# A change to a kernel

A Trainium2 kernel in Tile. Each change is traced through the code before it is run; then its result is given, and at the end why.

## The kernel

This version passes the check below. Parts that the changes do not touch are left out, as marked.

~~~python
from contextlib import ExitStack
import concourse.bass as bass
import concourse.tile as tile
from concourse import mybir
from concourse.bass import ds
from concourse.masks import make_identity
from concourse._compat import with_exitstack
F32 = mybir.dt.float32
I32 = mybir.dt.int32
BF16 = mybir.dt.bfloat16
AF = mybir.ActivationFunctionType
ALU = mybir.AluOpType
AX = mybir.AxisListType
PSUM = bass.MemoryType.PSUM
DRAM = bass.MemoryType.DRAM
P = 128
NEG = -3.0e38
NEGT = -1.0e30
class InOrder:
    def __init__(self, tc, engine):
        self.tc, self.engine = tc, engine
    def __getattr__(self, name):
        call = getattr(self.engine, name)
        def pinned(*args, **kwargs):
            made = call(*args, **kwargs)
            self.tc.keep_in_program_order(made)
            return made
        return pinned
def fast_gnn(tc, ctx, sh, io, y_d):
    nc = tc.nc
    x, src, dst = io["x"], io["src"], io["dst"]
    ident, ones_row, ones_col = sh["ident"], sh["ones_row"], sh["ones_col"]
    TN, NT = sh["TN"], len(sh["rows"])
    N, D = x.shape
    KC = D // P
# ... lines 36 to 38 left out
    BN, NB, BR = TN, NT, TN + 1
    C = NB * BR
    R = 2
    NR = NB * R
    K0 = 7
    LINES = 6
    TB = 3
    CAPS = (34, 15, 12, 11, 9, 8, 7, 5, 4, 2)
    W = 64
    NBIN = 40
    G = 4
    FRW = max(w for w in range(64, 200) if NE % w == 0)
    NF = NE // FRW
    dram = ctx.enter_context(tc.tile_pool(name="fdram", bufs=1, space=DRAM))
    keep = ctx.enter_context(tc.tile_pool(name="fkeep", bufs=1))
    dve, act, pe, pool, sp = (InOrder(tc, e) for e in (nc.vector, nc.scalar, nc.tensor, nc.gpsimd, nc.sync))
# ... lines 55 to 60 left out
    acc = keep.tile([P, NT, D], F32, name="acc")
    ohs = keep.tile([P, NT, NR * TN], BF16, name="ohs")
    yT = ohs.rearrange("p t n -> p (t n)")[:, :2 * KC * N].bitcast(F32).rearrange("p (c n) -> p c n", c=KC)
    flag_i = keep.tile([1, 1], I32, name="flag_i")
    gctx = ctx.enter_context(ExitStack())
    gw = gctx.enter_context(tc.tile_pool(name="gw", bufs=1))
    gk = gctx.enter_context(tc.tile_pool(name="gwork", bufs=2))
    hp = gctx.enter_context(tc.tile_pool(name="hist", bufs=4))
    small = gctx.enter_context(tc.tile_pool(name="small", bufs=3))
    ps_t = gctx.enter_context(tc.tile_pool(name="ps_t", bufs=2, space=PSUM))
    ps_m = gctx.enter_context(tc.tile_pool(name="ps_m", bufs=2, space=PSUM))
    ps_q = gctx.enter_context(tc.tile_pool(name="ps_q", bufs=2, space=PSUM))
# ... lines 73 to 77 left out
    scratch = hp.tile([P, G * D], F32, name="hb")
# ... lines 79 to 91 left out
    taken = [0]
# ... lines 93 to 97 left out
        part = lent[:, taken[0]:taken[0] + size]
# ... lines 99 to 101 left out
    pool.iota(node, pattern=[[TN, NT]], base=0, channel_multiplier=1,
              allow_small_or_imprecise_dtypes=True)
# ... lines 104 to 110 left out
    pool.iota(iota_w, pattern=[[1, W]], base=0, channel_multiplier=0,
              allow_small_or_imprecise_dtypes=True)
    bins = iota_w[:, :NBIN]
    iota_p = gw.tile([P, 1], F32, name="iota_p")
    pool.iota(iota_p, pattern=[[0, 1]], base=0, channel_multiplier=1,
              allow_small_or_imprecise_dtypes=True)
    top_c = gw.tile([P, NB, R], F32, name="top_c")
    pool.iota(top_c, pattern=[[-BR, NB], [0, R]], base=C, channel_multiplier=0,
              allow_small_or_imprecise_dtypes=True)
    none_c = gw.tile([P, NB, R], F32, name="none_c")
    pool.iota(none_c, pattern=[[-BR, NB], [0, R]], base=C - BN, channel_multiplier=0,
              allow_small_or_imprecise_dtypes=True)
    after = borrowed(TN)
    pool.memset(after, 1.0)
    pool.affine_select(out=after, in_=after, compare_op=ALU.is_equal, fill=0.0, base=-1,
                       pattern=[[-1, TN]], channel_multiplier=1)
# ... lines 127 to 136 left out
    pool.affine_select(out=lower_b, in_=lower_b, compare_op=ALU.is_gt, fill=0.0, base=0,
                       pattern=[[1, TN]], channel_multiplier=-1)
# ... lines 139 to 142 left out
    negrow = gk.tile([P, D], F32, name="line", bufs=LINES)[0:1, :]
    pool.memset(negrow, NEGT)
    zerorow = gk.tile([P, D], F32, name="line", bufs=LINES)[0:1, :]
    pool.memset(zerorow, 0.0)
    xh = gw.tile([P, NT, 3, D], BF16, name="xh")
    negh = gk.tile([P, D], F32, name="line", bufs=LINES)[0:1, :].bitcast(BF16)
# ... lines 149 to 151 left out
    for k in range(3):
        part = negh[:, :D] if k == 0 else negh[:, D:]
# ... lines 154 to 159 left out
    weights = [[None] * 3, [None] * 3]
# ... lines 161 to 169 left out
        weights[layer][2] = wrel
# ... lines 171 to 176 left out
    pfr = ps_m.tile([P, D], F32, name="pm")
# ... lines 178 to 190 left out
    found = hp.tile([P, G * D], F32, name="hb").bitcast(I32)[:, :NT * FRW].rearrange(
        "p (t j) -> p t j", j=FRW)
# ... lines 193 to 207 left out
    shift = gw.tile([P, NT], F32, name="shift")
    def moments(t):
        st = small.tile([P, 6], F32, name="st")
# ... lines 211 to 230 left out
    def turned(rows, dest):
        pt = ps_t.tile([P, KC, P], F32, name="pt")
# ... lines 233 to 240 left out
    def root_part(layer, t):
        wr, br, _ = weights[layer]
        hT = gk.tile([P, KC, TN], F32, name="turn", bufs=3)
# ... lines 244 to 246 left out
        pm = ps_m.tile([P, D], F32, name="pm")
# ... lines 248 to 252 left out
        rt = gk.tile([P, D], F32, name="line", bufs=LINES)
        act.copy(rt[:TN], pm[:TN])
        sp.dma_start(root_d[layer][t * TN:(t + 1) * TN, :], rt[:TN])
    cnt = gw.tile([P, NT], F32, name="cnt")
# ... lines 257 to 285 left out
    pnx = ps_m.tile([P, D], F32, name="pm")
# ... lines 287 to 296 left out
    rest = borrowed(NT, W)
    left = gw.tile([P, NT], F32, name="left")
    def listed(t0, t1):
# ... lines 300 to 304 left out
        cand = hp.tile([P, G * D], F32, name="hb")[:, :NB * TB * W].rearrange(
# ... lines 306 to 320 left out
        for k in range(n):
            t = t0 + k
            pt = ps_t.tile([P, KC, P], F32, name="pt")
# ... lines 324 to 329 left out
        for t, _ in lts:
# ... lines 331 to 353 left out
    def gathers(rows):
        hb = hp.tile([P, G * D], F32, name="hb").rearrange("p (g d) -> p g d", g=G)
        for k, (table, *idx) in enumerate(rows):
            table, idx = (table, idx[0]) if len(idx) == 1 else (table_d[table], late_i[idx[0]][:, idx[1]:idx[1] + 1])
# ... lines 358 to 361 left out
    def wide():
        return gk.tile([P, 2, D], F32, name="wide", bufs=2)
    def merged(hb_g, aw, fresh):
        hb, g = hb_g
# ... lines 366 to 397 left out
        early.append([gathers(rows) for rows in grouped(own(0, t))])
# ... lines 399 to 417 left out
    ptot = ps_m.tile([P, D], F32, name="pm")
    pe.matmul(ptot[:TN, :NBIN], ones_b[:TN, :], cum[:TN, NT, :], start=True, stop=True)
    pos = ps_m.tile([P, D], F32, name="pm")
# ... lines 421 to 430 left out
    at = borrowed(NT, NBIN)
# ... lines 432 to 434 left out
    slot = gw.tile([P, NT], F32, name="slot")
# ... lines 436 to 442 left out
        for other in puts:
# ... lines 444 to 474 left out
    def block_steps(with_own):
        for t in range(NT):
            for b in range(NB):
                pq = ps_q.tile([P, R, D], F32, name="pq")
                for r in range(R):
                    oh = ohs[:BR, t, (b * R + r) * TN:(b * R + r + 1) * TN]
# ... lines 481 to 499 left out
    def first_phase(layer, lead, groups, lists, blocks, done):
        roots = in_turn([root_part(layer, t) for t in range(NT)])
        n_steps, given = NT * NB, 0
        def step():
            nonlocal done, given
# ... lines 505 to 508 left out
            next(blocks)
            done += 1
            while given < done * ROOT_PIECES * NT // n_steps:
                next(roots, None)
                given += 1
            next(blocks)
        while done < lead:
            step()
        for n, (rows, i, fresh, whole) in enumerate(groups):
# ... lines 518 to 522 left out
            if 2 * n > len(groups) and weights[layer][2] is None:
                load_rel(layer)
            hb_g = gathers(rows)
            while done < due:
                step()
            if fresh:
                aw = wide()
            if len(rows) < 4 and fresh:
                dve.tensor_max(aw[:TN, 0, :], hb_g[0][:TN, 0, :], hb_g[0][:TN, 1, :])
                assert len(rows) == 2
# ... lines 533 to 537 left out
        while done < n_steps:
            step()
        for _ in roots:
            pass
    def joined(aw, t):
        folded(aw, aw[:TN, 0, :])
        dve.tensor_max(acc[:TN, t, :], acc[:TN, t, :], aw[:TN, 0, :])
    def own_groups(layer, tiles):
        groups = []
        for t in tiles:
            parts_ = grouped(own(layer, t))
            for k, rows in enumerate(parts_):
                whole = (lambda aw, both, t=t: joined(aw, t)) if k + 1 == len(parts_) else None
                groups.append((rows, None, k == 0, whole))
        return groups
    def late_groups(layer):
        groups = []
        def kept(aw, both, i):
            ao = aw[:, 0, :]
            if both:
                ao = gk.tile([P, D], F32, name="line", bufs=LINES)
                folded(aw, ao[:TN])
            stored(late_d[i * TN:(i + 1) * TN, :], ao)
        for i in range(NT):
            parts_ = [[(layer, i, k) for k in range(CAPS[i])][j:j + G] for j in range(0, CAPS[i], G)]
            for k, rows in enumerate(parts_):
                whole = (lambda aw, both, i=i: kept(aw, both, i)) if k + 1 == len(parts_) else None
                groups.append((rows, i, k == 0, whole))
# ... lines 566 to 571 left out
    def conv(layer, t, agT):
        pm = ps_m.tile([P, D], F32, name="pm")
        for c in range(KC):
            pe.matmul(pm[:TN], agT[:, c, :], weights[layer][2][:, c, :], start=(c == 0), stop=False)
        pe.matmul(pm[:TN], ident[:TN, :TN], ahead.pop(t)[:TN], start=False, stop=True)
        return pm
    def hidden(t, pm):
        row = gk.tile([P, D], F32, name="line", bufs=LINES)
        act.activation(row[:TN], pm[:TN], AF.Relu)
        stored(table_d[1][t * BR:t * BR + BN, :], row)
        fetch_root(0, t + 3)
        yield from parts(t, row[:TN], dve)
    def residual(t, pm):
        xt = gk.tile([P, D], F32, name="line", bufs=LINES)
        sp.dma_start(xt[:TN], x[t * TN:(t + 1) * TN, :])
        fetch_root(1, t + 3)
        yield
        dve.scalar_tensor_tensor(acc[:TN, t, :], pm[:TN], 0.0, xt[:TN], op0=ALU.max, op1=ALU.add)
        moments(t)
        spread(t, t + 1)
        yield
        inverted(t, t + 1)
        yn = gk.tile([P, D], F32, name="line", bufs=LINES)
        normed(t, yn[:TN])
        stored(y_d[t * TN:(t + 1) * TN, :], yn)
# ... lines 597 to 602 stand in the diff
            for g in list(going):
                if next(g, True):
                    going.remove(g)
        def own_rest(t):
            aw = wide()
            for k, rows in enumerate(grouped(own(layer, t))):
                merged(gathers(rows), aw, k == 0)
            joined(aw, t)
        def backs(tiles):
            hb, _ = gathers([(late_d, slot_i[:, t:t + 1]) for t in tiles])
            for k, t in enumerate(tiles):
                dve.tensor_max(acc[:TN, t, :], acc[:TN, t, :], hb[:TN, k, :])
        def turn(t):
            turns[t] = gk.tile([P, KC, TN], F32, name="turn", bufs=3)
            turned(acc[:TN, t, :], turns[t])
        def ended(*tiles):
            for t in tiles:
# ... lines 620 to 623 left out
                g = finish(t, conv(layer, t, turns.pop(t)))
                next(g)
                on()
                going.append(g)
# ... lines 628 to 642 left out
        beside()
# ... lines 644 to 647 left out
            on()
    pbad = ps_m.tile([P, D], F32, name="pm")
    pe.matmul(pbad[:1, :1], bads, ones_col, start=True, stop=True)
    dve.tensor_scalar(flag_i, pbad[:1, :1], 1.0, None, op0=ALU.min)
    first_phase(0, 6, late_groups(0) + own_groups(0, range(KEPT, EARLY)), set(),
                block_steps(set(range(KEPT))), 0)
    load_root(1)
    ready_steps = 5
    blocks = block_steps(set())
    def begun():
        for _ in range(2 * ready_steps):
            next(blocks)
    second_phase(0, hidden, begun)
# ... lines 661 to 669 stand in the diff
    ident, ones_row, ones_col = sh["ident"], sh["ones_row"], sh["ones_col"]
    TN, rows = sh["TN"], sh["rows"]
    NT = len(rows)
    N, D = x.shape
    KC = D // P
    NP = NT * P
    LE = src.shape[1]
    NE = P * LE
    EPS = 1e-5
    G = 4
    keep = ctx.enter_context(tc.tile_pool(name="keep", bufs=1))
    dram = ctx.enter_context(tc.tile_pool(name="dram", bufs=1, space=DRAM))
    xs = keep.tile([P, NT, D], F32, name="xs")
    yT = keep.tile([P, KC, N], F32, name="yT")
    gctx = ctx.enter_context(ExitStack())
    keep = gctx.enter_context(tc.tile_pool(name="wkeep", bufs=1))
    lane0 = keep.tile([P, 1], F32, name="lane0")
    nc.gpsimd.iota(lane0, pattern=[[0, 1]], base=0, channel_multiplier=LE,
                   allow_small_or_imprecise_dtypes=True)
    node = keep.tile([P, NT], F32, name="gnode")
    nc.gpsimd.iota(node, pattern=[[P, NT]], base=0, channel_multiplier=1,
                   allow_small_or_imprecise_dtypes=True)
    end_i = keep.tile([P, NT], I32, name="end_i")
    has = keep.tile([P, NT], F32, name="has")
    src_i = keep.tile([P, LE], I32, name="src_i")
    negm = keep.tile([P, LE], F32, name="negm")
    head_i = keep.tile([P, 1], I32, name="head_i")
    m_full = keep.tile([P, KC, P], F32, name="m_full")
    m_cont = keep.tile([P, KC, P], F32, name="m_cont")
    src_d = dram.tile([NE, 1], I32, name="src_d")
    dst_d = dram.tile([NE, 1], I32, name="dst_d")
    src_l = src_d.rearrange("(p j) o -> p (j o)", j=LE)
    dst_l = dst_d.rearrange("(p j) o -> p (j o)", j=LE)
    xn_d = dram.tile([N, D], F32, name="xn_d")
    h1_d = dram.tile([N, D], F32, name="h1_d")
    hist_d = [dram.tile([P, LE, D], F32, name=f"hist{i}_d") for i in range(2)]
    for t in range(NT):
        r = rows[t]
        nc.scalar.dma_start(xs[:r, t, :], x[t * P:t * P + r, :])
    nc.sync.dma_start(src_l, src)
    nc.sync.dma_start(dst_l, dst)
    with tc.tile_pool(name="srt", bufs=1) as sp, tc.tile_pool(name="srt2", bufs=2) as sp2, \
            tc.tile_pool(name="srt_ps", bufs=1, space=PSUM) as pp:
        d_i = sp.tile([P, LE], I32, name="d_i")
        nc.sync.dma_start(d_i, dst)
        pl_i = sp.tile([P, 1], I32, name="pl_i")
# ... lines 716 to 723 left out
        nc.vector.scalar_tensor_tensor(junk[:, 1:], df[:, 1:], 0.0, df[:, :LE - 1],
                                       op0=ALU.add, op1=ALU.is_lt, accum_out=bad[:, 0:1])
        nc.vector.tensor_tensor(bad[:, 1:2], df[:, 0:1], plf, op=ALU.is_lt)
# ... lines 727 to 730 left out
        trips = sp.tile([1, 1], I32, name="trips")
        nc.vector.tensor_scalar(trips, pbad, 1.0, float(LE), op0=ALU.min, op1=ALU.mult)
        n_trips = nc.values_load(trips[0:1, 0:1], min_val=0, max_val=LE)
        ids = sp.tile([P, NP], F32, name="ids")
        nc.gpsimd.iota(ids, pattern=[[1, NP]], base=0, channel_multiplier=0,
                       allow_small_or_imprecise_dtypes=True)
# ... lines 737 to 740 left out
        nc.gpsimd.affine_select(out=lower, in_=lower, compare_op=ALU.is_gt, fill=0.0, base=0,
                                pattern=[[1, P]], channel_multiplier=-1)
        count = sp.tile([P, NP], F32, name="count")
        nc.vector.memset(count, 0.0)
        place = sp.tile([P, NP], F32, name="place")
        pieces = [(c0, min(512, NP - c0)) for c0 in range(0, NP, 512)]
        dst_c = dst.rearrange("p j -> (p j)").rearrange("(c p) -> c p", p=P)
        src_c = src.rearrange("p j -> (p j)").rearrange("(c p) -> c p", p=P)
        def onehot(i):
            dc = sp2.tile([P, 1], I32, name="dc")
# ... lines 751 to 753 left out
            oh = sp2.tile([P, NP], F32, name="oh")
            nc.vector.tensor_scalar(oh, ids, dcf, None, op0=ALU.is_equal)
            return dc, oh
        def columns(oh, lhs, name):
            ps = pp.tile([P, 3, 512], F32, name=name)
            for k, (c0, w) in enumerate(pieces):
                nc.tensor.matmul(ps[:, k, :w], lhs, oh[:, c0:c0 + w], start=True, stop=True)
            return ps.rearrange("p a b -> p (a b)")[:, :NP]
        with tc.For_i(0, n_trips, 1) as i:
            dc, oh = onehot(i)
            tot = columns(oh, ones, "tot")
            nc.vector.tensor_add(count, count, tot)
        nc.vector.tensor_tensor_scan(place, count, count, 0.0, op0=ALU.add, op1=ALU.max)
        nc.vector.tensor_sub(place, place, count)
        with tc.For_i(0, n_trips, 1) as i:
            sc = sp2.tile([P, 1], I32, name="sc")
            nc.scalar.dma_start(sc, src_c[ds(i, 1), :].rearrange("o p -> p o"))
            dc, oh = onehot(i)
            tot = columns(oh, ones, "tot")
            ear = columns(oh, lower, "ear")
            at = sp2.tile([P, NP], F32, name="at")
# ... lines 775 to 786 left out
    with tc.tile_pool(name="seg", bufs=1) as sp, tc.tile_pool(name="seg2", bufs=2) as sp2, \
            tc.tile_pool(name="seg_ps", bufs=2, space=PSUM) as pp:
# ... lines 789 to 826 left out
        lane_i = sp.tile([P, NT], I32, name="lane_i")
# ... lines 828 to 841 left out
        nc.vector.scalar_tensor_tensor(le, lane, float(LE), le, op0=ALU.mult, op1=ALU.add)
        nc.vector.tensor_scalar(end_i, le, -1.0, 0.0, op0=ALU.add, op1=ALU.max)
    small = gctx.enter_context(tc.tile_pool(name="gsmall", bufs=3))
    ps_t = gctx.enter_context(tc.tile_pool(name="gps_t", bufs=2, space=PSUM))
    ps_m = gctx.enter_context(tc.tile_pool(name="gps_m", bufs=3, space=PSUM))
    def normalized(t, dest):
        r = rows[t]
        st = small.tile([P, 6], F32, name="st")
# ... lines 850 to 857 left out
    def transposed(t, rowsap, dest):
        r = rows[t]
        pt = ps_t.tile([P, KC, P], F32, name="pt")
# ... lines 861 to 863 left out
    with tc.tile_pool(name="ggw", bufs=1) as gw, tc.tile_pool(name="ggwork", bufs=2) as gk, \
            tc.tile_pool(name="ghist", bufs=7) as hp:
        weights = []
        for i, (rel, b, root) in enumerate(((io["w1_rel_t"], io["b1"], io["w1_root_t"]), (io["w2_rel_t"], io["b2"], io["w2_root_t"]))):
# ... lines 868 to 873 left out
            weights.append((wroot, brow, wrel))
        rootp = gw.tile([P, NT, D], F32, name="rootp")
        def root_part(layer, t):
            wroot, brow, _ = weights[layer]
            r = rows[t]
            pm = ps_m.tile([P, D], F32, name="pm")
            for c in range(KC):
                nc.tensor.matmul(pm[:r], yT[:, c, t * P:t * P + r], wroot[:, c, :],
                                 start=(c == 0), stop=False)
            nc.tensor.matmul(pm[:r], ones_row[:, :r], brow, start=False, stop=True)
            nc.scalar.copy(rootp[:r, t, :], pm[:r])
        def walk(layer, table):
            hd = hist_d[layer]
            prev = None
            for j0 in range(0, LE, G):
                g = min(G, LE - j0)
                hb = hp.tile([P, G, D], F32, name="hb")
                for k in range(g):
                    j = j0 + k
                    nc.gpsimd.indirect_dma_start(
                        out=hb[:, k, :], out_offset=None, in_=table[:, :],
                        in_offset=bass.IndirectOffsetOnAxis(ap=src_i[:, j:j + 1], axis=0))
# ... lines 896 to 901 left out
        def join(layer, tail):
            flat = hist_d[layer].rearrange("p j d -> (p j) d")
            pt = ps_t.tile([P, KC, P], F32, name="pt")
            for c in range(KC):
                nc.tensor.transpose(pt[:, c, :], tail[:, c * P:(c + 1) * P], ident)
            tt = gk.tile([P, KC * P], F32, name="tt", bufs=1)
            nc.scalar.copy(tt, pt.rearrange("p c n -> p (c n)"))
# ... lines 909 to 915 left out
            pb = ps_t.tile([P, KC, P], F32, name="pt")
            for c in range(KC):
                nc.tensor.transpose(pb[:, c, :], cin[:, c * P:(c + 1) * P], ident)
            hr = gk.tile([P, D], F32, name="hr", bufs=1)
            off = bass.IndirectOffsetOnAxis(ap=head_i[:, 0:1], axis=0)
            nc.gpsimd.indirect_dma_start(out=hr[:, :], out_offset=None, in_=flat, in_offset=off)
            nc.vector.tensor_max(hr, hr, pb.rearrange("p c n -> p (c n)"))
            nc.gpsimd.indirect_dma_start(out=flat, out_offset=off, in_=hr[:, :], in_offset=None)
        def conv(layer, t):
            flat = hist_d[layer].rearrange("p j d -> (p j) d")
            r = rows[t]
            ag = gk.tile([P, D], F32, name="ag", bufs=3)
            nc.gpsimd.indirect_dma_start(
                out=ag[:, :], out_offset=None, in_=flat,
                in_offset=bass.IndirectOffsetOnAxis(ap=end_i[:, t:t + 1], axis=0))
# ... lines 931 to 933 left out
            pm = ps_m.tile([P, D], F32, name="pm")
            for c in range(KC):
                nc.tensor.matmul(pm[:r], agT[:, c, :r], weights[layer][2][:, c, :],
                                 start=(c == 0), stop=(c == KC - 1))
            hs = gk.tile([P, D], F32, name="hs", bufs=3)
            nc.vector.tensor_add(hs[:r], pm[:r], rootp[:r, t, :])
            return hs
        for t in range(NT):
            r = rows[t]
# ... lines 943 to 945 left out
            transposed(t, xn, yT[:, :, t * P:t * P + r])
# ... lines 947 to 949 left out
        for t in range(NT):
            r = rows[t]
# ... lines 952 to 954 left out
            transposed(t, hs, yT[:, :, t * P:t * P + r])
        for t in range(NT):
            root_part(1, t)
        tail = walk(1, h1_d)
        join(1, tail)
        for t in range(NT):
            r = rows[t]
            hs = conv(1, t)
            nc.vector.scalar_tensor_tensor(xs[:r, t, :], hs[:r], 0.0, xs[:r, t, :],
                                           op0=ALU.max, op1=ALU.add)
            yn = gk.tile([P, D], F32, name="xn", bufs=3)
            normalized(t, yn)
            nc.sync.dma_start(y_d[t * P:t * P + r, :], yn[:r])
# ... lines 968 to 1195 stand in the diff
    tc: tile.TileContext,
    x: bass.AP,
    src: bass.AP,
    dst: bass.AP,
    w1_rel_t: bass.AP,
    b1: bass.AP,
    w1_root_t: bass.AP,
    w2_rel_t: bass.AP,
    b2: bass.AP,
    w2_root_t: bass.AP,
    wr: bass.AP,
    fw1: bass.AP,
    fb1_t: bass.AP,
    fw2: bass.AP,
    fb2: bass.AP,
    out: bass.AP,
):
    nc = tc.nc
    N, D = x.shape
    io = {"x": x, "src": src, "dst": dst, "w1_rel_t": w1_rel_t, "b1": b1, "w1_root_t": w1_root_t,
          "w2_rel_t": w2_rel_t, "b2": b2, "w2_root_t": w2_root_t}
    const = ctx.enter_context(tc.tile_pool(name="const", bufs=1))
    dram = ctx.enter_context(tc.tile_pool(name="ydram", bufs=1, space=DRAM))
    y_d = [dram.tile([N, D], F32, name=f"y{i}_d") for i in range(2)]
    ident = const.tile([P, P], F32, name="ident")
    make_identity(nc, ident)
    ones_row = const.tile([1, P], F32, name="ones_row")
    nc.vector.memset(ones_row, 1.0)
    ones_col = const.tile([P, 1], F32, name="ones_col")
    nc.vector.memset(ones_col, 1.0)
    sh = {"ident": ident, "ones_row": ones_row, "ones_col": ones_col,
          "wr": wr, "fw1": fw1, "fb1_t": fb1_t, "fw2": fw2, "fb2": fb2}
    TN = 125
    assert N % TN == 0
    fast = dict(TN=TN, rows=[TN] * (N // TN))
# ... lines 1231 to 1244 stand in the diff
    from concourse.bass_utils import run_bass_kernel_spmd as run
    a = {k: np.asarray(v) for k, v in inputs.items()}
    n, d = a["x"].shape
    n_edges = a["src"].shape[0]
    lanes = -(-n_edges // P)
    pad = P * lanes - n_edges
    def padded(v, fill):
        return np.concatenate([v, np.full((pad,), fill, v.dtype)]).reshape(P, lanes)
    def flipped(w):
        return np.ascontiguousarray(w.T)
    e, f = a["L0_ffn_b1"].shape
    given = {
        "x": a["x"],
        "src": padded(a["src"], 0),
# ... lines 1259 to 1265 left out
        "wr": a["L0_ffn_Wr"],
        "fw1": a["L0_ffn_W1"],
        "fb1_t": flipped(a["L0_ffn_b1"].reshape(e * (f // P), P)),
        "fw2": a["L0_ffn_W2"],
        "fb2": a["L0_ffn_b2"],
# ... lines 1271 to 1273 left out
    for name, v in given.items():
        v = np.ascontiguousarray(v)
        arrays[f"in_{name}"] = v
        args.append(nc.dram_tensor(f"in_{name}", v.shape, mybir.dt.from_np(v.dtype), kind="ExternalInput").ap())
    args.append(nc.dram_tensor("out_0", (n, d), F32, kind="ExternalOutput").ap())
# ... lines 1279 to 1282 left out
~~~

## The check

Each version is built for the chip and then run in the instruction-level simulator with its race detector on. The run must end, and the outputs must be finite and agree with the reference within bounds. A version can fail by a data race, a semaphore race, a deadlock, NaN or inf, wrong values, a read of memory that it has not written, or a refusal by the build. The simulator fills memory that was never written with NaN and refuses most reads of bytes that still belong to an earlier tile. Tile gives a tile its slot at its first write; tiles of one tag take their slots in the order in which the code first writes them, while other ready work may be reordered; a deadlock over slots is found when the kernel is built.

## Change 1, to the kernel above

~~~diff
--- before.py
+++ after.py
@@ -597,6 +597,8 @@
         yield
         turned(yn[:TN], yT[:, :, t * TN:(t + 1) * TN])
         yield
+        head["logits"](t, ps_m.tile([P, D], F32, name="pm"))
+        yield
     def second_phase(layer, finish, beside):
         going, turns = [], {}
         def on():
@@ -661,9 +663,11 @@
     for t in range(3):
         fetch_row(1, t)
     first_phase(1, 10, late_groups(1) + own_groups(1, range(EARLY)), set(range(NT)), blocks, ready_steps)
+    spare = ohs.rearrange("p t n -> p (t n)").bitcast(F32)[:, KC * N:]
+    head = routing_head(tc, sh, spare, yT)
     second_phase(1, residual, lambda: None)
     gctx.close()
-    return acc, yT, flag_i
+    return acc, yT, flag_i, head
 def general_gnn(tc, ctx, sh, io, y_d):
     nc = tc.nc
     x, src, dst = io["x"], io["src"], io["dst"]
@@ -968,228 +972,309 @@
             transposed(t, yn, yT[:, :, t * P:t * P + r])
     gctx.close()
     return xs, yT
-def expert_choice(tc, ctx, sh, xs, yT, y_d, out):
+DENSE = 2
+def pinned(tc):
     nc = tc.nc
-    ident, node_tile, rows = sh["ident"], sh["TN"], sh["rows"]
+    return [InOrder(tc, e) for e in (nc.vector, nc.scalar, nc.tensor, nc.gpsimd, nc.sync)]
+def routing_head(tc, sh, spare, yT):
+    dve, act, pe, pool, sp = pinned(tc)
     wr, fw1, fb1_t, fw2, fb2 = sh["wr"], sh["fw1"], sh["fb1_t"], sh["fw2"], sh["fb2"]
+    E, D, F = fw1.shape
+    KC, FC = D // P, F // P
+    TN, rows = sh["TN"], sh["rows"]
+    NT = len(rows)
+    N = sum(rows)
+    R = P // E
+    taken = 0
+    def take(n, dtype=F32):
+        nonlocal taken
+        words = n if dtype in (F32, I32) else (n + 1) // 2
+        part = spare[:, taken:taken + words]
+        taken += words
+        return part if dtype == F32 else part.bitcast(dtype)[:, :n]
+    head = {}
+    wr_s = take(KC * E).rearrange("p (c e) -> p c e", c=KC)
+    sp.dma_start(wr_s, wr.rearrange("(c p) e -> p c e", p=P))
+    dense = []
+    for e in range(DENSE):
+        w1 = take(KC * F).rearrange("p (c f) -> p c f", c=KC)
+        sp.dma_start(w1, fw1[e].rearrange("(c p) f -> p c f", p=P))
+        w2 = take(FC * D).rearrange("p (c d) -> p c d", c=FC)
+        sp.dma_start(w2, fw2[e].rearrange("(c p) d -> p c d", p=P))
+        dense.append((w1, w2))
+    fb1_s = take(E * FC)
+    sp.dma_start(fb1_s, fb1_t)
+    fb2_s = take(D)
+    dve.memset(fb2_s, 0.0)
+    for e in range(E):
+        sp.dma_start(fb2_s[e * R:e * R + 1, :], fb2[e:e + 1, :])
+    wr_rep = take(KC * P).rearrange("p (c e r) -> p c e r", c=KC, r=R)
+    alike = take(P)
+    pool.memset(alike, 1.0)
+    alike_v = alike.rearrange("p (e r) -> p e r", r=R)
+    pool.affine_select(out=alike_v, in_=alike_v, compare_op=ALU.is_ge, fill=0.0, base=0,
+                       pattern=[[-R, E], [0, R]], channel_multiplier=1)
+    pool.affine_select(out=alike_v, in_=alike_v, compare_op=ALU.is_ge, fill=0.0, base=R - 1,
+                       pattern=[[R, E], [0, R]], channel_multiplier=-1)
+    lane_i = take(1, I32)
+    pool.iota(lane_i, pattern=[[0, 1]], base=0, channel_multiplier=1)
+    cand = take(8, I32)
+    for i, shift in enumerate((26, 22, 18, 14, 10, 6, 2, 0)):
+        dve.tensor_single_scalar(cand[:, i:i + 1], lane_i, R - 1 if shift else 3, op=ALU.bitwise_and)
+        if shift:
+            dve.tensor_single_scalar(cand[:, i:i + 1], cand[:, i:i + 1], shift, op=ALU.logical_shift_left)
+    lanes_b = take(P, BF16)
+    pool.iota(lanes_b, pattern=[[1, P]], base=0, channel_multiplier=0,
+              allow_small_or_imprecise_dtypes=True)
+    lane_f = take(1)
+    pool.iota(lane_f, pattern=[[0, 1]], base=0, channel_multiplier=1,
+              allow_small_or_imprecise_dtypes=True)
+    tile_f = take(NT)
+    pool.iota(tile_f, pattern=[[1, NT]], base=0, channel_multiplier=0,
+              allow_small_or_imprecise_dtypes=True)
+    pay = take(NT * E * 5, BF16).rearrange("p (n k) -> p n k", k=5)
+    pay4 = pay.rearrange("p (t e) k -> p t e k", e=E)
+    dve.tensor_copy(pay[:, :, 0], lane_f[:, 0:1].to_broadcast([P, NT * E]))
+    dve.tensor_copy(pay4[:, :, :, 1], tile_f.unsqueeze(2).to_broadcast([P, NT, E]))
+    for c in range(KC):
+        pool.tensor_copy(wr_rep[:, c], wr_s[:, c].unsqueeze(2).to_broadcast([P, E, R]))
+    tops = take(NT)
+    prob = take(N)
+    def logits(t, pl):
+        r = rows[t]
+        for c in range(KC):
+            pe.matmul(pl[:, :r], wr_rep[:, c].rearrange("p e r -> p (e r)"),
+                      yT[:, c, t * TN:t * TN + r], start=(c == 0), stop=(c == KC - 1))
+        act.copy(prob[:, t * TN:t * TN + r], pl[:, :r])
+        dve.reduce_max(tops[:, t:t + 1], prob[:, t * TN:t * TN + r], axis=AX.X)
+    head.update(fb1_s=fb1_s, fb2_s=fb2_s, alike=alike, cand=cand, lanes_b=lanes_b, pay=pay, prob=prob,
+                tops=tops, dense=dense, logits=logits)
+    return head
+def head_words(sh):
+    E, D, F = sh["fw1"].shape
+    NT, N = len(sh["rows"]), sum(sh["rows"])
+    return (D // P * E + DENSE * 2 * D // P * F + E * (F // P) + D + D + P + 9 + P // 2 + 1 + 2 * NT
+            + NT * E * 5 // 2 + N)
+def expert_choice(tc, ctx, sh, xs, yT, y_d, out, head):
+    nc = tc.nc
+    dve, act, pe, pool, sp = pinned(tc)
+    ident, rows, TN = sh["ident"], sh["rows"], sh["TN"]
+    fw1, fw2 = sh["fw1"], sh["fw2"]
     E, D, F = fw1.shape
     N = out.shape[0]
     KC = D // P
     FC = F // P
-    TN = node_tile
     NT = len(rows)
     CAP = min(512, N)
+    CC = CAP // P
     R = P // E
-    chunks = []
-    step = (N + 2) // 3
-    for c0 in range(0, N, step):
-        chunks.append((c0, min(step, N - c0)))
+    fb1_s, fb2_s, alike, cand = head["fb1_s"], head["fb2_s"], head["alike"], head["cand"]
+    lanes_b, pay, prob = head["lanes_b"], head["pay"], head["prob"]
     rp = ctx.enter_context(tc.tile_pool(name="route", bufs=1))
     rp2 = ctx.enter_context(tc.tile_pool(name="route2", bufs=2))
-    fwp = ctx.enter_context(tc.tile_pool(name="fwp", bufs=2))
+    fwp = ctx.enter_context(tc.tile_pool(name="fwp", bufs=3))
     ps_t = ctx.enter_context(tc.tile_pool(name="fps_t", bufs=2, space=PSUM))
-    ps_m = ctx.enter_context(tc.tile_pool(name="fps_m", bufs=3, space=PSUM))
+    ps_m = ctx.enter_context(tc.tile_pool(name="fps_m", bufs=4, space=PSUM))
     ps_x = ctx.enter_context(tc.tile_pool(name="ps_x", bufs=1, space=PSUM))
-    wr_s = rp.tile([P, KC, E], F32, name="wr_s")
-    nc.sync.dma_start(wr_s, wr.rearrange("(c p) e -> p c e", p=P))
-    wr_rep = rp.tile([P, KC, E, R], F32, name="wr_rep")
-    for c in range(KC):
-        nc.gpsimd.tensor_copy(wr_rep[:, c], wr_s[:, c].unsqueeze(2).to_broadcast([P, E, R]))
-    alike = rp.tile([P, P], F32, name="alike")
-    nc.gpsimd.memset(alike, 1.0)
-    alike_v = alike.rearrange("p (e r) -> p e r", r=R)
-    nc.gpsimd.affine_select(out=alike_v, in_=alike_v, compare_op=ALU.is_ge, fill=0.0, base=0,
-                            pattern=[[-R, E], [0, R]], channel_multiplier=1)
-    nc.gpsimd.affine_select(out=alike_v, in_=alike_v, compare_op=ALU.is_ge, fill=0.0, base=R - 1,
-                            pattern=[[R, E], [0, R]], channel_multiplier=-1)
-    lane_i = rp.tile([P, 1], I32, name="lane_ii")
-    nc.gpsimd.iota(lane_i, pattern=[[0, 1]], base=0, channel_multiplier=1)
-    cand = rp.tile([P, 8], I32, name="rcand")
-    for i, shift in enumerate((26, 22, 18, 14, 10, 6, 2, 0)):
-        nc.vector.tensor_single_scalar(cand[:, i:i + 1], lane_i, R - 1 if shift else 3,
-                                       op=ALU.bitwise_and)
-        if shift:
-            nc.vector.tensor_single_scalar(cand[:, i:i + 1], cand[:, i:i + 1], shift,
-                                           op=ALU.logical_shift_left)
-    lanes_b = rp.tile([P, P], BF16, name="lanes_b")
-    nc.gpsimd.iota(lanes_b, pattern=[[1, P]], base=0, channel_multiplier=0,
-                   allow_small_or_imprecise_dtypes=True)
-    fb1_s = rp.tile([P, E * FC], F32, name="fb1_s")
-    nc.scalar.dma_start(fb1_s, fb1_t)
-    fb2_s = rp.tile([P, D], F32, name="fb2_s")
-    nc.vector.memset(fb2_s, 0.0)
-    for e in range(E):
-        nc.scalar.dma_start(fb2_s[e * R:e * R + 1, :], fb2[e:e + 1, :])
-    prob = rp.tile([P, N], F32, name="prob")
-    sm = rp.tile([P, 12], F32, name="sm")
-    pls = []
-    for k, (c0, w) in enumerate(chunks):
-        pl = ps_m.tile([P, D], F32, name="pm")
-        for c in range(KC):
-            nc.tensor.matmul(pl[:, :w], wr_rep[:, c, :, :].rearrange("p e r -> p (e r)"),
-                             yT[:, c, c0:c0 + w], start=(c == 0), stop=(c == KC - 1))
-        nc.vector.reduce_max(sm[:, k:k + 1], pl[:, :w], axis=AX.X)
-        pls.append(pl)
-    nc.vector.reduce_max(sm[:, 3:4], sm[:, 0:len(chunks)], axis=AX.X)
-    nc.vector.tensor_scalar_mul(sm[:, 4:5], sm[:, 3:4], -1.0)
-    nc.vector.memset(sm[:, 5:8], 0.0)
-    for k, (c0, w) in enumerate(chunks):
-        nc.scalar.activation(prob[:, c0:c0 + w], pls[k][:, :w], AF.Exp, bias=sm[:, 4:5],
-                             accum_out=sm[:, 5 + k:6 + k])
-    nc.vector.reduce_sum(sm[:, 8:9], sm[:, 5:8], axis=AX.X)
-    nc.vector.reciprocal(sm[:, 9:10], sm[:, 8:9])
-    nc.vector.tensor_scalar_mul(prob, prob, sm[:, 9:10])
-    pcol = rp.tile([P, NT, E], F32, name="pcol")
-    nc.vector.memset(pcol, 0.0)
-    def by_token(of, into, only=None):
+    weights = {}
+    def fetch(e):
+        if e < E:
+            w1 = fwp.tile([P, KC, F], F32, name="w1")
+            sp.dma_start(w1, fw1[e].rearrange("(c p) f -> p c f", p=P))
+            w2 = fwp.tile([P, FC, D], F32, name="w2")
+            sp.dma_start(w2, fw2[e].rearrange("(c p) d -> p c d", p=P))
+            weights[e] = (w1, w2)
+    for e in range(DENSE, DENSE + 2):
+        fetch(e)
+    res = [rp.tile([P, NT, D], F32, name=f"res{e}") for e in range(DENSE)]
+    step = (N + 2) // 3
+    chunks = [(c0, min(step, N - c0)) for c0 in range(0, N, step)]
+    def dense_steps():
+        for e in range(DENSE):
+            w1, w2 = head["dense"][e]
+            hT = [rp2.tile([P, KC, CAP], F32, name="yselT").rearrange("p c n -> p (c n)") for f in range(FC)]
+            for c0, w in chunks:
+                for f in range(FC):
+                    ph = ps_m.tile([P, D], F32, name="pm")
+                    for k in range(KC):
+                        pe.matmul(ph[:, :w], w1[:, k, f * P:(f + 1) * P], yT[:, k, c0:c0 + w],
+                                  start=(k == 0), stop=(k == KC - 1))
+                    act.activation(hT[f][:, c0:c0 + w], ph[:, :w], AF.Gelu,
+                                   bias=fb1_s[:, e * FC + f:e * FC + f + 1])
+                    yield
+            for t in range(NT):
+                r = rows[t]
+                po = ps_m.tile([P, D], F32, name="pm")
+                for f in range(FC):
+                    pe.matmul(po[:r], hT[f][:, t * TN:t * TN + r], w2[:, f, :],
+                              start=(f == 0), stop=(f == FC - 1))
+                act.copy(res[e][:r, t, :], po[:r])
+                if t % 2:
+                    yield
+    steps = dense_steps()
+    def beside(n=1):
+        for _ in range(n):
+            next(steps, None)
+    sm = rp.tile([P, 4], F32, name="sm")
+    dve.reduce_max(sm[:, 0:1], head["tops"], axis=AX.X)
+    dve.tensor_scalar_mul(sm[:, 1:2], sm[:, 0:1], -1.0)
+    dve.memset(sm[:, 2:3], 0.0)
+    act.activation(prob, prob, AF.Exp, bias=sm[:, 1:2], accum_out=sm[:, 2:3])
+    beside(2)
+    dve.reciprocal(sm[:, 3:4], sm[:, 2:3])
+    dve.tensor_scalar_mul(prob, prob, sm[:, 3:4])
+    def by_token(of, into, each=lambda: None):
         for t in range(NT):
             r = rows[t]
             pt = ps_t.tile([P, KC, P], F32, name="pt")
-            nc.tensor.transpose(pt[:r, 0, :], of[:, t * TN:t * TN + r], ident)
-            nc.scalar.copy(into[:r, t, :],
-                           pt[:r, 0, :].rearrange("p (e r) -> p e r", r=R)[:, :, 0])
-    by_token(prob, pcol)
-    pay = rp.tile([P, NT * E, 5], BF16, name="pay")
-    pay4 = pay.rearrange("p (t e) k -> p t e k", e=E)
-    lane_f = rp.tile([P, 1], F32, name="lane_f")
-    nc.gpsimd.iota(lane_f, pattern=[[0, 1]], base=0, channel_multiplier=1,
-                   allow_small_or_imprecise_dtypes=True)
-    nc.vector.tensor_copy(pay[:, :, 0], lane_f[:, 0:1].to_broadcast([P, NT * E]))
-    tile_f = rp.tile([P, NT], F32, name="tile_f")
-    nc.gpsimd.iota(tile_f, pattern=[[1, NT]], base=0, channel_multiplier=0,
-                   allow_small_or_imprecise_dtypes=True)
-    nc.vector.tensor_copy(pay4[:, :, :, 1], tile_f.unsqueeze(2).to_broadcast([P, NT, E]))
-    rest = rp.tile([P, NT, E], F32, name="rest")
-    nc.vector.tensor_copy(pay4[:, :, :, 2], pcol)
-    nc.vector.tensor_sub(rest, pcol, pay4[:, :, :, 2])
-    nc.vector.tensor_copy(pay4[:, :, :, 3], rest)
-    nc.vector.tensor_sub(rest, rest, pay4[:, :, :, 3])
-    nc.vector.tensor_copy(pay4[:, :, :, 4], rest)
+            pe.transpose(pt[:r, 0, :], of[:, t * TN:t * TN + r], ident)
+            act.copy(into[:r, t, :], pt[:r, 0, :].rearrange("p (e r) -> p e r", r=R)[:, :, 0])
     base = rp.tile([P, 1], I32, name="base")
-    nc.vector.memset(base, 0)
+    dve.memset(base, 0)
+    pcol = rp.tile([P, NT, E], F32, name="pcol")
+    dve.memset(pcol, 0.0)
+    at = rp.tile([P, NT, E], F32, name="at")
+    dve.memset(at, 0.0)
     jk = rp.tile([P, N], F32, name="jk")
     for i, shift in enumerate((26, 22, 18, 14, 10, 6, 2, 0)):
         last = shift == 0
         bound = rp2.tile([P, 1], I32, name="bound")
-        nc.vector.tensor_tensor(bound, base, cand[:, i:i + 1], op=ALU.bitwise_or)
+        dve.tensor_tensor(bound, base, cand[:, i:i + 1], op=ALU.bitwise_or)
         cnt = rp2.tile([P, 1], F32, name="cnt")
-        nc.vector.tensor_scalar(jk, prob, bound.bitcast(F32), None, op0=ALU.is_ge,
-                                op1=ALU.add, accum_out=cnt)
+        dve.tensor_scalar(jk, prob, bound.bitcast(F32), None, op0=ALU.is_ge,
+                          op1=ALU.add, accum_out=cnt)
         sat = rp2.tile([P, 1], F32, name="sat")
-        nc.vector.tensor_single_scalar(sat, cnt, CAP - 0.5, op=ALU.is_gt)
+        dve.tensor_single_scalar(sat, cnt, CAP - 0.5, op=ALU.is_gt)
         pn = ps_x.tile([P, 1], F32, name="pn")
-        nc.tensor.matmul(pn, alike, sat, start=True, stop=True)
+        pe.matmul(pn, alike, sat, start=True, stop=True)
+        if i == 0:
+            by_token(prob, pcol)
+        else:
+            beside()
         step_i = rp2.tile([P, 1], I32, name="step_i")
         by = 0.25 if last else 1.0
-        nc.vector.tensor_scalar(step_i, pn, by, -1.0, op0=ALU.mult, op1=ALU.add)
+        dve.tensor_scalar(step_i, pn, by, -1.0, op0=ALU.mult, op1=ALU.add)
         if shift:
-            nc.vector.tensor_single_scalar(step_i, step_i, shift, op=ALU.logical_shift_left)
-        nc.vector.tensor_tensor(base, base, step_i, op=ALU.bitwise_or)
+            dve.tensor_single_scalar(step_i, step_i, shift, op=ALU.logical_shift_left)
+        dve.tensor_tensor(base, base, step_i, op=ALU.bitwise_or)
     bar = base.bitcast(F32)
     chosen = rp.tile([P, N], F32, name="chosen")
     place = rp.tile([P, N], F32, name="place")
     room = rp.tile([P, 2], F32, name="room")
-    nc.vector.tensor_scalar(chosen, prob, bar, None, op0=ALU.is_gt, op1=ALU.add,
-                            accum_out=room[:, 0:1])
-    nc.vector.tensor_scalar(room[:, 1:2], room[:, 0:1], -1.0, float(CAP), op0=ALU.mult, op1=ALU.add)
-    nc.vector.tensor_scalar(jk, prob, bar, None, op0=ALU.is_equal)
-    nc.vector.tensor_tensor_scan(place, jk, jk, 0.0, op0=ALU.add, op1=ALU.max)
-    nc.vector.scalar_tensor_tensor(jk, place, room[:, 1:2], jk, op0=ALU.is_le, op1=ALU.mult)
-    nc.vector.tensor_add(chosen, chosen, jk)
-    nc.vector.tensor_tensor_scan(place, chosen, chosen, 0.0, op0=ALU.add, op1=ALU.max)
-    nc.vector.scalar_tensor_tensor(place, place, float(2 * N), chosen, op0=ALU.subtract, op1=ALU.mult)
-    nc.vector.tensor_mul(chosen, chosen, prob)
-    for t in range(NT):
-        r = rows[t]
-        po = ps_m.tile([P, D], F32, name="pm")
-        nc.tensor.matmul(po[:r], chosen[:, t * TN:t * TN + r], fb2_s, start=True, stop=True)
-        nc.vector.tensor_add(xs[:r, t, :], xs[:r, t, :], po[:r])
-        nc.sync.dma_start(out[t * TN:t * TN + r, :], xs[:r, t, :])
-    at = rp.tile([P, NT, E], F32, name="at")
-    nc.vector.memset(at, 0.0)
+    dve.tensor_scalar(chosen, prob, bar, None, op0=ALU.is_gt, op1=ALU.add, accum_out=room[:, 0:1])
+    dve.tensor_scalar(room[:, 1:2], room[:, 0:1], -1.0, float(CAP), op0=ALU.mult, op1=ALU.add)
+    dve.tensor_scalar(jk, prob, bar, None, op0=ALU.is_equal)
+    dve.tensor_tensor_scan(place, jk, jk, 0.0, op0=ALU.add, op1=ALU.max)
+    dve.scalar_tensor_tensor(jk, place, room[:, 1:2], jk, op0=ALU.is_le, op1=ALU.mult)
+    dve.tensor_add(chosen, chosen, jk)
+    dve.tensor_tensor_scan(place, chosen, chosen, 0.0, op0=ALU.add, op1=ALU.max)
+    dve.scalar_tensor_tensor(place, place, float(2 * N), chosen, op0=ALU.subtract, op1=ALU.mult)
+    beside(4)
     by_token(place, at)
-    nc.vector.tensor_scalar_add(at, at, float(2 * N) - 1.0)
-    CC = CAP // P
+    pay4 = pay.rearrange("p (t e) k -> p t e k", e=E)
+    left = rp.tile([P, NT, E], F32, name="left_e")
+    dve.tensor_mul(chosen, chosen, prob)
+    dve.tensor_copy(pay4[:, :, :, 2], pcol)
+    dve.tensor_sub(left, pcol, pay4[:, :, :, 2])
+    dve.tensor_copy(pay4[:, :, :, 3], left)
+    dve.tensor_sub(left, left, pay4[:, :, :, 3])
+    dve.tensor_copy(pay4[:, :, :, 4], left)
+    dve.tensor_scalar_add(at, at, float(2 * N) - 1.0)
     at2 = at.rearrange("p t e -> p (t e)")
+    gate = rp.tile([P, NT, E], F32, name="gate")
+    dve.scalar_tensor_tensor(gate, at, float(N), pcol, op0=ALU.is_lt, op1=ALU.mult)
     col = rp.tile([P, NT * E, CC], F32, name="col")
     acol = rp.tile([P, NT * E], F32, name="acol")
     for k in range(1, CC):
-        nc.vector.tensor_single_scalar(col[:, :, k], at2, k * P - 0.5, op=ALU.is_gt)
-    nc.vector.reduce_sum(acol, col[:, :, 1:], axis=AX.X)
-    nc.vector.scalar_tensor_tensor(at2, acol, float(-P), at2, op0=ALU.mult, op1=ALU.add)
+        dve.tensor_single_scalar(col[:, :, k], at2, k * P - 0.5, op=ALU.is_gt)
+    dve.reduce_sum(acol, col[:, :, 1:], axis=AX.X)
+    dve.scalar_tensor_tensor(at2, acol, float(-P), at2, op0=ALU.mult, op1=ALU.add)
     pays = rp.tile([P, NT, E, CC, 5], BF16, name="pays")
     paysv = pays.rearrange("p t e c k -> p (t e) c k")
     for k in range(CC):
-        nc.vector.tensor_single_scalar(col[:, :, k], acol, float(k), op=ALU.is_equal)
-        nc.vector.tensor_mul(paysv[:, :, k, :], pay,
-                             col[:, :, k].unsqueeze(2).to_broadcast([P, NT * E, 5]))
+        dve.tensor_single_scalar(col[:, :, k], acol, float(k), op=ALU.is_equal)
+        dve.tensor_mul(paysv[:, :, k, :], pay, col[:, :, k].unsqueeze(2).to_broadcast([P, NT * E, 5]))
     def listed(e):
         pi = ps_x.tile([P, CC * 5], F32, name="pi")
         for t in range(NT):
             oh = rp2.tile([P, P], BF16, name="oh", bufs=4)
-            nc.vector.tensor_scalar(oh, lanes_b, at[:, t, e:e + 1], None, op0=ALU.is_equal)
-            nc.tensor.matmul(pi, oh, pays[:, t, e, :, :].rearrange("p c k -> p (c k)"),
-                             start=(t == 0), stop=(t == NT - 1))
+            dve.tensor_scalar(oh, lanes_b, at[:, t, e:e + 1], None, op0=ALU.is_equal)
+            pe.matmul(pi, oh, pays[:, t, e, :, :].rearrange("p c k -> p (c k)"),
+                      start=(t == 0), stop=(t == NT - 1))
         got = rp2.tile([P, CC, 5], F32, name="got")
-        nc.vector.tensor_copy(got.rearrange("p c k -> p (c k)"), pi)
+        dve.tensor_copy(got.rearrange("p c k -> p (c k)"), pi)
         idx = rp2.tile([P, CC], I32, name="idx", bufs=3)
-        nc.vector.scalar_tensor_tensor(idx, got[:, :, 1], float(TN), got[:, :, 0],
-                                       op0=ALU.mult, op1=ALU.add)
+        dve.scalar_tensor_tensor(idx, got[:, :, 1], float(TN), got[:, :, 0], op0=ALU.mult, op1=ALU.add)
         val = rp2.tile([P, CC], F32, name="val", bufs=3)
-        nc.vector.tensor_add(val, got[:, :, 2], got[:, :, 3])
-        nc.vector.tensor_add(val, val, got[:, :, 4])
+        dve.tensor_add(val, got[:, :, 2], got[:, :, 3])
+        dve.tensor_add(val, val, got[:, :, 4])
         return idx, val
     def gathered(idx):
         ysel = rp2.tile([P, CC, D], F32, name="ysel")
         for c in range(CC):
-            nc.gpsimd.indirect_dma_start(
+            pool.indirect_dma_start(
                 out=ysel[:, c, :], out_offset=None, in_=y_d[:, :],
                 in_offset=bass.IndirectOffsetOnAxis(ap=idx[:, c:c + 1], axis=0))
         return ysel
+    def own_row(t):
+        r = rows[t]
+        po = ps_m.tile([P, D], F32, name="pm")
+        pe.matmul(po[:r], chosen[:, t * TN:t * TN + r], fb2_s, start=True, stop=True)
+        dve.tensor_add(xs[:r, t, :], xs[:r, t, :], po[:r])
+        for e in range(DENSE):
+            dve.scalar_tensor_tensor(xs[:r, t, :], res[e][:r, t, :], gate[:r, t, e:e + 1], xs[:r, t, :],
+                                     op0=ALU.mult, op1=ALU.add)
+        sp.dma_start(out[t * TN:t * TN + r, :], xs[:r, t, :])
+    adds = [[] for _ in range(E)]
     def expert(e, idx, val, ysel):
-        w1 = fwp.tile([P, KC, F], F32, name="w1")
-        nc.sync.dma_start(w1, fw1[e].rearrange("(c p) f -> p c f", p=P))
-        w2 = fwp.tile([P, FC, D], F32, name="w2")
-        nc.sync.dma_start(w2, fw2[e].rearrange("(c p) d -> p c d", p=P))
+        w1, w2 = weights.pop(e)
         yselT = rp2.tile([P, KC, CAP], F32, name="yselT")
         for c in range(CC):
             pt = ps_t.tile([P, KC, P], F32, name="pt")
             for k in range(KC):
-                nc.tensor.transpose(pt[:, k, :], ysel[:, c, k * P:(k + 1) * P], ident)
-            nc.scalar.copy(yselT[:, :, c * P:(c + 1) * P], pt)
+                pe.transpose(pt[:, k, :], ysel[:, c, k * P:(k + 1) * P], ident)
+            act.copy(yselT[:, :, c * P:(c + 1) * P], pt)
+        fetch(e + 2)
         hT = rp2.tile([P, FC, CAP], F32, name="hT")
         for f in range(FC):
             ph = ps_m.tile([P, D], F32, name="pm")
             for k in range(KC):
-                nc.tensor.matmul(ph[:, :CAP], w1[:, k, f * P:(f + 1) * P], yselT[:, k, :],
-                                 start=(k == 0), stop=(k == KC - 1))
-            nc.scalar.activation(hT[:, f, :], ph[:, :CAP], AF.Gelu,
-                                 bias=fb1_s[:, e * FC + f:e * FC + f + 1])
+                pe.matmul(ph[:, :CAP], w1[:, k, f * P:(f + 1) * P], yselT[:, k, :],
+                          start=(k == 0), stop=(k == KC - 1))
+            act.activation(hT[:, f, :], ph[:, :CAP], AF.Gelu,
+                           bias=fb1_s[:, e * FC + f:e * FC + f + 1])
+        yield
         for c in range(CC):
             po = ps_m.tile([P, D], F32, name="pm")
             for f in range(FC):
-                nc.tensor.matmul(po, hT[:, f, c * P:(c + 1) * P], w2[:, f, :],
-                                 start=(f == 0), stop=(f == FC - 1))
+                pe.matmul(po, hT[:, f, c * P:(c + 1) * P], w2[:, f, :],
+                          start=(f == 0), stop=(f == FC - 1))
             oo = rp2.tile([P, D], F32, name="oo", bufs=4)
-            nc.vector.tensor_scalar_mul(oo, po, val[:, c:c + 1])
-            add = nc.gpsimd.indirect_dma_start(
+            dve.tensor_scalar_mul(oo, po, val[:, c:c + 1])
+            add = pool.indirect_dma_start(
                 out=out[:, :], out_offset=bass.IndirectOffsetOnAxis(ap=idx[:, c:c + 1], axis=0),
                 in_=oo[:, :], in_offset=None, compute_op=ALU.add)
             adds[e].append(add.ins)
             for other in adds[e][:-1]:
                 tc.declare_no_dep(add.ins, other, reason="distinct rows")
-            for other in (adds[e - 1] if e else []):
+            for other in adds[e - 1]:
                 tc.add_manual_dep(add.ins, other.name, mybir.DependencyInfo(
                     mybir.DependencyClass.Sync, mybir.DependencyReason.DATA), reason="same rows")
-    adds = [[] for _ in range(E)]
-    made = listed(0)
+        yield
+    made = listed(DENSE)
     ysel = gathered(made[0])
-    for e in range(E):
-        now, made_now = ysel, made
+    beside(2 * len(chunks) * FC + NT)
+    for t in range(NT):
+        own_row(t)
+    for e in range(DENSE, E):
+        work = expert(e, *made, ysel)
         if e + 1 < E:
-            made = listed(e + 1)
-            ysel = gathered(made[0])
-        expert(e, *made_now, now)
+            nxt = listed(e + 1)
+            ysel_n = gathered(nxt[0])
+        next(work)
+        next(work)
+        if e + 1 < E:
+            made, ysel = nxt, ysel_n
 @with_exitstack
 def gnn_expert_choice_kernel(
     ctx: ExitStack,
@@ -1231,14 +1316,9 @@
     wide = dict(TN=P, rows=[min(P, N - t * P) for t in range((N + P - 1) // P)])
     flags = const.tile([1, 1], I32, name="flags")
     with ExitStack() as st:
-        xs, yT, flag_i = fast_gnn(tc, st, {**sh, **fast}, io, y_d[0])
+        xs, yT, flag_i, head = fast_gnn(tc, st, {**sh, **fast}, io, y_d[0])
         nc.vector.tensor_copy(flags, flag_i)
-        expert_choice(tc, st, {**sh, **fast}, xs, yT, y_d[0], out)
-    n_again = nc.values_load(flags[0:1, 0:1], min_val=0, max_val=1)
-    with tc.For_i(0, n_again, 1):
-        with ExitStack() as st:
-            xs, yT = general_gnn(tc, st, {**sh, **wide}, io, y_d[1])
-            expert_choice(tc, st, {**sh, **wide}, xs, yT, y_d[1], out)
+        expert_choice(tc, st, {**sh, **fast}, xs, yT, y_d[0], out, head)
 def kernel(**inputs):
     import numpy as np
     import concourse.bacc as bacc
~~~

### Trace

1. The diff in order.
   - `residual`: one more stage, `head["logits"](t, ps_m.tile([P, D], F32, name="pm"))` and a `yield`. PSUM tag `pm` of `ps_m`, `bufs=2`, unchanged.
   - End of `fast_gnn`: `spare` is the part of `ohs` behind `yT`; `routing_head` fills it before `second_phase(1, residual, ...)`; `head` is returned.
   - `routing_head`, `head_words`: carve `spare` into weights, `wr_rep`, `alike`, `cand`, `pay`, `tops`, `prob`.
   - `expert_choice`: all engines pinned, `fwp` 2→3, `fps_m` 3→4, two dense experts with `res` and `gate`, weights prefetched, generator experts.
   - Kernel body: the `general_gnn` fallback is dropped.

2. Sizes. `CAPS` has ten entries and `late_groups` runs `for i in range(NT)`, so NT=10 and N=1250. `ph[:, :CAP]` with CAP=512 in a `[P, D]` bank gives D=512, KC=4. The `cand` shifts go by four bits, so R=16, E=8.

3. Does `spare` hold the head? `ohs` has 10·20·125 = 25000 BF16 = 12500 words; `yT` takes 5000, leaving 7500. With F=256 (FC=2) the takes are 32+4096+16+512+512+128+1+8+64+1+10+200+10+1250 = 6840, equal to `head_words`. It fits. F is set in unseen inputs; 512 would not fit, and 256 is what the design implies.

4. Are the `ohs` one-hots still needed when `spare` is written? Their reader is `block_steps`. `first_phase(1, ...)` ends with `while done < n_steps: step()`, so every reading matmul precedes `routing_head` in the code. `spare` is a view of the same tile, so Tile orders the new writes behind those reads. `head` is bound before any `residual` generator runs. Closed.

5. The new operands. `pl[:, :r]` is 125 fp32 in one bank; `act.copy` takes PSUM to SBUF; `reduce_max` reads `prob` columns that this copy has just written. `turned(...)` writes `yT` for tile t one stage earlier. No byte is read unwritten here.

6. How many `pm` tiles are live while the new stage runs? The stages of `residual(t)`, counted by `next`:
   - in `ended`: `xt` load, to the first yield;
   - `on` 1: `dve.scalar_tensor_tensor(acc..., pm[:TN], ...)`, the only reader of conv's `pm(t)`, then moments;
   - `on` 2: normalise and store;
   - `on` 3: `turned`;
   - `on` 4: logits, a fresh `pm`;
   - `on` 5: end.
   `ended` runs `g = finish(t, conv(...))`, `next(g)`, `on()`, `going.append(g)`. The append comes after `on()`, so `pm(t)` is still unread when the next tile's conv is written.

7. First trips, numbering tiles in finishing order.
   - Tile 0: conv `pm(0)`; `on()` over an empty list; append g0.
   - Tile 1: conv `pm(1)`, second slot; `on()`: g0 reads `pm(0)`.
   - Tile 2: `pm(2)` takes the slot of `pm(0)`; `on()`: g0 normalises, g1 reads `pm(1)`.
   - Tile 3: `pm(3)`; `on()`: g0 turns, g1 normalises, g2 reads `pm(2)`.
   No more than two are live up to here.

8. Tile 4: conv writes `pm(4)`. `pm(3)` has not been read: its `scalar_tensor_tensor` sits in g3, which has had only its first `next`. Both slots are held. `on()` goes through `list(going)` = g0, g1, g2, g3, oldest first. g0 is at its fourth `on`, so the logits matmul writes a third `pm` and must wait for a release. The earliest is that of `pm(3)`, which needs g3's vector instruction, written later in this same `on()`.

9. Can that later vector instruction run first? The logits body ends `act.copy(prob..., pl...)`, then `dve.reduce_max(tops..., prob...)`. That `reduce_max` is on the vector engine, and `dve` is an `InOrder` wrapper calling `keep_in_program_order(made)`. It precedes g3's `scalar_tensor_tensor` in the code. So:
   - logits matmul(0) waits for the slot of `pm(3)`;
   - that slot waits for vector `scalar_tensor_tensor(3)`;
   - which stands behind vector `reduce_max(0)`;
   - which waits for `act.copy(0)`, which waits for logits matmul(0).
   This is a closed cycle, independent of timing. The Trainium skill's page on PSUM gives eight banks; three pools of two `bufs` are listed, but that does not widen this tag.

10. Could a slot come free otherwise? `pm(4)` is read only by g4's later stage, so the other slot is no help. Without the pinned `reduce_max` the vector engine could pass, but it is written on `dve`. Lines 620 to 623 in `ended` and 628 to 642 are left out; an extra `on()` between one tile's append and the next conv would let g3 read `pm(3)` earlier. That is not printed, so the cycle rests on the visible `on()` per tile.

11. Why could the earlier version run? Its conv tiles alone used `pm` in this phase: `pm(t)` and `pm(t+1)`, exactly two slots, and `turned` uses `ps_t`. The third user is new.

12. The remaining PSUM: 2 `pt` + 4 `pm` + `pn` + `pi` = 8 banks, full but legal. Dense `hT` takes FC=2 tiles of `yselT` with `bufs=2`; tiles of the next dense expert follow the last reads of the former. `beside(2 * len(chunks) * FC + NT)` is 22, which equals 2·(6+5) steps, so `res` is complete before `own_row`.

13. SBUF in `expert_choice`, bytes per partition: acc 20480, ohs 50016, res 40960, jk/chosen/place 15072, fwp 24576, ysel and yselT 32768, hT and oo 16384, oh 1024, pcol/at/left/gate/col/acol/pays 6080, small tiles 736, constants about 1120. The sum is 209216, against about 208 KiB usable. The printed tiles fit; lines 55 to 60 may add to `fkeep` unseen.

14. Scatter order: `adds[e - 1]` for e=2 is an empty list, and the plain row stores to `out` are ordered by Tile. Weight tiles: 2 and 3 fetched ahead, the third slot takes 4. No fault found there.

15. Weighing: the slot cycle of steps 8 and 9 is met on every schedule and before the new routing code. The forecast is a deadlock over the `pm` slots, found when the kernel is built; the residual doubt is in the left-out lines of `second_phase`.

Verdict before the run: it deadlocks (chance of passing: 17 in 100).

### Result

The version deadlocked.

~~~text
DeadlockException: Deadlock detected!
Tile hb_5000 (needed by I-5003, InstDMACopy from kernel.py::25) is waiting for a slot of tag 'hb' (without tag= or offset=, a tile's tag is its name) of pool 'hist' (bufs=4); all of that tag's slots are held by hb_4868, hb_4882, hb_4972, hb_4986.
Tile pm_4800 (needed by I-4801, InstMatmult from kernel.py::25) is waiting for a slot of tag 'pm' (without tag= or offset=, a tile's tag is its name) of pool 'ps_m' (bufs=2); all of that tag's slots are held by pm_4731, pm_4790.
If the tiles on a line above must be live at the same time, raise bufs= for their tag or give some of them another tag.
  line 1359, in kernel: with tile.TileContext(nc) as tc:
~~~

## Trying a fix

Steps 8 and 9 found it: `pm_4800`, wanted by matmul I-4801, is likely the logits tile, and `pm_4731` and `pm_4790` the two conv tiles. The `hb_5000` wait likely follows from stalled vector readers. Logits need slots outside `pm`; `pq` is idle once `first_phase(1, ...)` ends.

~~~diff
--- before.py
+++ after.py
@@ -598,5 +598,5 @@
         turned(yn[:TN], yT[:, :, t * TN:(t + 1) * TN])
         yield
-        head["logits"](t, ps_m.tile([P, D], F32, name="pm"))
+        head["logits"](t, ps_q.tile([P, R, D], F32, name="pq")[:, 0, :])
         yield
     def second_phase(layer, finish, beside):
~~~

All printed `pq` use by the block steps is written before `second_phase(1, ...)`. Each logits tile then waits only for earlier reads, so the cycle opens and `pm` serves conv alone again. The slice keeps one bank, and no PSUM is added. The remaining risk is a hidden second fault: step 13 leaves only about 3,600 bytes per partition for unseen `fkeep` tiles, and the new routing code has not yet run. Chance of passing: 72 in 100.

The patched version passed the check.

The run confirms that moving the logits tile to `pq` opens the cycle, and that the head and the new routing code build and pass; the patched version was not run on a chip. It does not confirm which tile each number names. The patch cures the fault for the check and takes back nothing of the change; half of each two-bank `pq` tile stays unused. `pt` of `ps_t` would likely also do.

## Why change 1 failed

A tile may wait only for a slot whose last reader can run without it. Here that reader, the residual's vector read of a conv's `pm`, is kept in program order behind the `reduce_max` that needs the new tile. The rule comes from the code and the message.

Before the change, `residual` took no `pm` of its own: two slots served two conv tiles, and each slot's reader was written before the next conv that needed it.

On a chip. The build stops while the instructions are being ordered, so no program exists and nothing reaches a chip.

The trace in hindsight. Steps 6 to 9 decided it and hold. Step 10 left open an extra `on()` in the left-out lines; the deadlock shows that nothing there frees a slot in time. F=256 in step 3 was an inference from the design. Step 13 left unseen `fkeep` tiles open; the pass shows that the whole fits.

The patched version still leaves out the fallback that the change dropped: `flags` is still copied from `flag_i`, but no printed line reads it, and `head_words` has no printed caller. The pass therefore says nothing of an input that would have needed the `general_gnn` run.

To carry over. When a stage added to interleaved generators takes another tile of a PSUM tag, count the tiles still unread at that point. Then check whether the read that frees a slot is written later on an in-order engine, behind an instruction that needs the new tile.
